# A change to a kernel

A Trainium2 kernel in raw Bass. Each change is traced through the code before it is run; then its result is given, and at the end why.

## The inputs

From the reference program:

~~~python
kernel_name = 'mk_xattn_seq_d2_seqx_r4_999e5a'
~~~

The reference program's inputs, by name, type and shape:

~~~text
x: float32 [1, 2048, 256]
ctx_768: float32 [1, 1601, 192]
L0_xattn_W_proj: float32 [192, 256]
L0_xattn_b_proj: float32 [256]
L0_xattn_g_state: float32 [256]
L0_xattn_beta_state: float32 [256]
L0_xattn_g_input: float32 [256]
L0_xattn_beta_input: float32 [256]
L0_xattn_g_out: float32 [256]
L0_xattn_beta_out: float32 [256]
L0_xattn_W_u: float32 [512, 256]
L0_xattn_b_u: float32 [256]
L0_xattn_W_r: float32 [512, 256]
L0_xattn_b_r: float32 [256]
L0_xattn_W_n: float32 [512, 256]
L0_xattn_b_n: float32 [256]
L1_xattn_ln1_g: float32 [256]
L1_xattn_ln1_b: float32 [256]
L1_xattn_ln2_g: float32 [256]
L1_xattn_ln2_b: float32 [256]
L1_xattn_ln3_g: float32 [256]
L1_xattn_ln3_b: float32 [256]
L1_xattn_sa_wq: float32 [256, 256]
L1_xattn_sa_bq: float32 [256]
L1_xattn_sa_wk: float32 [256, 256]
L1_xattn_sa_bk: float32 [256]
L1_xattn_sa_wv: float32 [256, 256]
L1_xattn_sa_bv: float32 [256]
L1_xattn_sa_wo: float32 [256, 256]
L1_xattn_sa_bo: float32 [256]
L1_xattn_ca_wq: float32 [256, 256]
L1_xattn_ca_bq: float32 [256]
L1_xattn_ca_wk: float32 [256, 192]
L1_xattn_ca_bk: float32 [256]
L1_xattn_ca_wv: float32 [256, 192]
L1_xattn_ca_bv: float32 [256]
L1_xattn_ca_wo: float32 [256, 256]
L1_xattn_ca_bo: float32 [256]
L1_xattn_mlp_w1: float32 [1024, 256]
L1_xattn_mlp_b1: float32 [1024]
L1_xattn_mlp_w2: float32 [256, 1024]
L1_xattn_mlp_b2: float32 [256]
~~~

## The kernel

This version passes the check below. Parts that the changes do not touch are left out, as marked.

~~~python
from contextlib import ExitStack
import numpy as np
import concourse.bass as bass
from concourse import mybir
F32 = mybir.dt.float32
F32R = mybir.dt.float32r
I32 = mybir.dt.int32
ALU = mybir.AluOpType
ACT = mybir.ActivationFunctionType
AX = mybir.AxisListType.X
P = 128
T = 2048
L = 1601
D = 256
CTX = 192
KC = CTX // 2
TILES = T // P
CHUNK = 512
CHUNKS = T // CHUNK
TPC = CHUNK // P
LT = -(-L // P)
LLAST = L - (LT - 1) * P
HEADS, HD = 16, 16
GROUPS = 4
GH = HEADS // GROUPS
GP = GROUPS // 2
HID = 4 * D
# ... lines 28 to 30 left out
NPART = 2
ROWS = 3 * HD
SROW = ROWS
NROW = ROWS + NPART
HALF = 64
LPAD = L + 3
QBLOCK = (0, 0, 1)
KBLOCK = (0, 1, 0)
HP = HEADS // 2
QLOADS = 2 * len(QBLOCK)
QSLOADS = QLOADS + 2
KLOADS = 2 * len(KBLOCK)
BOUND = 32.0 / SCALE
AMGM = 64.0
# ... lines 45 to 51 left out
ROWS1 = ["L1_xattn_sa_bv", "L1_xattn_sa_bo", "L1_xattn_ca_bo", "L1_xattn_mlp_b2"]
# ... lines 53 to 70 left out
class Map:
    def __init__(self, nc, start, end):
        self.nc, self.at, self.end = nc, start, end
    def region(self, nbytes):
        off = self.at
        self.at += -(-nbytes // 32) * 32
        assert self.at <= self.end, (self.at, self.end)
        return off
    def put(self, name, shape, dt, off):
        return self.nc.alloc_sbuf_tensor_at(name, shape, dt, offset=off)
    def new(self, name, shape, dt):
        return self.put(name, shape, dt, self.region(int(np.prod(shape[1:])) * 4))
class Chain:
    def __init__(self, eng, sem):
        self.eng, self.sem, self.base, self.n = eng, sem, 0, 0
# ... lines 86 to 98 left out
def build(nc, ctx, d, out):
    def sem(name):
        return ctx.enter_context(nc.semaphore(name))
# ... lines 102 to 107 left out
    X = m.new("X", [P, TILES, D], F32)
    small = m.new("small", [P, 256], F32)
    flag = m.new("flag", [1, 3], I32)
    oKST = m.region(HP * T * 4)
    oV = m.region(TILES * HEADS * 32 * 4)
    oQST = m.region(HP * CHUNK * 4)
    oP = m.region(4 * 2 * CHUNK * 4)
    oON = m.region(GROUPS * CHUNK * 4 + 2 * CHUNK * 4)
    oREC = m.region(CHUNK * 4)
    oWOP = m.region(GROUPS * D * 4)
    oXH = m.region(TPC * D * 4 + 2 * CHUNK * 4)
    Rp = m.new("Rp", [HEADS, NPART, CHUNK], F32)
    oW1 = m.region(2 * HID * 4)
    oSCR = m.region(8 * CHUNK * 4)
    stack = m.put("stack", [P, HP * T], F32, oKST)
    KST = [stack[:, 0:HP * n].rearrange("p (h n) -> p h n", h=HP) for n in (T, LPAD)]
# ... lines 124 to 129 left out
    REC = m.put("REC", [P, CHUNK], F32, oREC)
# ... lines 131 to 134 left out
    W2 = m.put("W2", [P, HID // P, D], F32, oKST + -(-HP * LPAD * 4 // 32) * 32)
    HIDT = m.put("HIDT", [P, HID // P, CHUNK], F32, oSCR)
    s = Map(nc, oSCR, m.at)
    SQ = s.new("SQ", [P, 2, CHUNK], F32)
# ... lines 139 to 167 stand in the diff
    E1 = m.put("E1", [P, D], F32, oWOP + D * 4)
    E2 = m.put("E2", [P, D], F32, oWOP + 2 * D * 4)
    PS = ctx.enter_context(nc.psum_tensor("PS", [P, 8, CHUNK], F32))
    flat = PS[:, :, :].rearrange("p b n -> p (b n)")
    qd = [nc.dram_tensor(f"q_parts_{a}", [NPART, D, T], F32, kind="Internal").ap() for a in range(2)]
    kd = [nc.dram_tensor(f"k_parts_{a}", [NPART, D, (T, L)[a]], F32, kind="Internal").ap() for a in range(2)]
    sd = [nc.dram_tensor(f"shift_{a}", [NPART, HEADS, T], F32, kind="Internal").ap() for a in range(2)]
    od = nc.dram_tensor("ones_rows", [NPART, HP * T], F32, kind="Internal").ap()
    vd = nc.dram_tensor("v_cross", [P, LT * HEADS * 32], F32, kind="Internal").ap()
    def col(name, c=0):
        i = 2 * COLS.index(name) + c
        return cols[:, i:i + 1]
    def row(name):
        if name in ROWS0:
            return rows0[:, ROWS0.index(name), :]
        return rows1[:, ROWS1.index(name), :]
    BRH, NEGM, NEGR, SUM0, RS0, STAT, AG, NVAR, NA, NB, NY, NI = 0, 2, 4, 6, 8, 10, 40, 50, 54, 58, 62, 66
    KM, KMT, NCF, QM, QMT, TB, FM, MX = 70, 80, 82, 84, 92, 94, 97, 128
    AGX, NYX = 192, 224
# ... lines 187 to 193 stand in the diff
        l0_scores l0_negmax l0_exp l0_pT l0_pT_taken l0_routed l0_hat l0_hatT l0_concat
        l0_gates l0_rtanh l0_ubiased l0_utanh l0_rps l0_candps l0_candz l0_cand l0_x1
        ln1_hat ln1_T ln1_taken qkv_unit v_unit_taken out_stored end_stored""".split()
    S = {n: sem(n) for n in names}
    s_ctx = [sem(f"ctx_loaded{i}") for i in range(len(pieces(L)))]
    s_xt = [sem(f"xt_loaded{i}") for i in range(2)]
    per = """scores exp pv heads paired decided sums sums_taken normed y y_taken hat hT hc unit unit_taken gelu mlp
        mlp_taken out_ready flag_row flag wop""".split()
    A = [{n: sem(f"{('self', 'cross')[a]}_{n}") for n in per} for a in range(2)]
# ... lines 203 to 209 stand in the diff
    KEYS = (T, L)
    def key_rows(a, kt):
        return min(P, KEYS[a] - kt * P)
    CK, SQK, CQ = 0, 2 * CHUNKS, 6 * CHUNKS
    def numbered(entries):
        out, u = [], 0
        for e in entries:
            out.append((None if e[0] in ("norm", "T", "shift") else u,) + e)
            u += e[0] not in ("norm", "T", "shift")
        return out
    pcs = pieces(L)
    stage1 = ([("tokF", n, w, mm) for n, w in pcs for mm in range(2)] + [("tokT", kt, 0, 0) for kt in range(LT)])
    for i, (n, w) in enumerate(pcs):
        stage1 += [("k", n, w, mm) for mm in range(2)]
# ... lines 224 to 239 stand in the diff
        if kind in ("k", "q"):
# ... lines 241 to 252 stand in the diff
    def wait_parts_stored(eng, n, kind=""):
        for mm in range(2):
            eng.wait_ge(S[f"{kind}parts_stored{mm}"], 16 * n)
    def events(a, first):
        NK = NKS[a]
# ... lines 258 to 281 left out
    def _(sp):
        sp.dma_start(WPJ[:], d["Wproj"].rearrange("(c p) n -> p c n", p=KC)).then_inc(S["wproj_loaded"], 16)
# ... lines 284 to 288 left out
        for i in range(len(ROWS0)):
            sp.dma_start(rows0[:, i, :], d["rows0"][i, :].partition_broadcast(P)).then_inc(S["const_loaded"], 16)
            if i == 0:
                for j, n in enumerate(("cak", "cav")):
                    sp.dma_start(CAKV[:, j], d[n].rearrange("(c p) n -> p c n", p=KC)).then_inc(S["cakv_loaded"], 16)
        sp.dma_start(headsum[:], d["headsum"]).then_inc(S["const_loaded"], 16)
        sp.dma_start(od, d["ones"]).then_inc(S["ones_copied"], 16)
        sp.dma_start(ident[:], d["ident"]).then_inc(S["const_loaded"], 16)
        sp.dma_start(spread[:], d["spread"]).then_inc(S["const_loaded"], 16)
        for i in range(2):
            sp.dma_start(XT[:, i], d["xT"].rearrange("(c p) t -> p c t", p=P)[:, :, i * P:(i + 1) * P]) \
                .then_inc(s_xt[i], 16)
        sp.dma_start(X[:], d["x"].rearrange("(n p) d -> p n d", p=P)).then_inc(S["x_loaded"], 16)
        for i, n in enumerate(("Wu", "Wr", "Wn")):
            sp.dma_start(W0[:, i], d[n].rearrange("(c p) n -> p c n", p=P)).then_inc(S["w0_loaded"], 16)
        for i in range(len(ROWS1)):
            sp.dma_start(rows1[:, i, :], d["rows1"][i, :].partition_broadcast(P)).then_inc(S["rows1_loaded"], 16)
# ... lines 306 to 316 stand in the diff
                for b, part in enumerate(QBLOCK):
                    rows = qd[a][part, g * GH * HD:(g + 1) * GH * HD, bass.ds(c * CHUNK, CHUNK)] \
                        .rearrange("(j two d) n -> two d j n", two=2, d=HD)
                    for odd in range(2):
                        at_ = odd * HALF + b * HD
                        sp.dma_start(QST[at_:at_ + HD, 2 * g:2 * g + 2, :], rows[odd]).then_inc(s_to, 16)
            def load_shift(c, g, s_to):
                rows = sd[a][:, g * GH:(g + 1) * GH, bass.ds(c * CHUNK, CHUNK)] \
                    .rearrange("r (j two) n -> two r j n", two=2)
                for odd in range(2):
                    sp.dma_start(QST[odd * HALF + SROW:odd * HALF + NROW, 2 * g:2 * g + 2, :], rows[odd]) \
# ... lines 328 to 353 stand in the diff
                sp.wait_ge(S["v_cross_stored"], 16)
                for g in range(GROUPS):
                    last = (CHUNKS - 1) * GROUPS * NKS[0] + (g + 1) * NKS[0]
# ... lines 357 to 359 left out
                    for b, part in enumerate(KBLOCK):
                        rows = kd[1][part, g * GH * HD:(g + 1) * GH * HD, :] \
                            .rearrange("(j two d) n -> two d j n", two=2, d=HD)
                        for odd in range(2):
                            at_ = odd * HALF + b * HD
                            sp.dma_start(KST[1][at_:at_ + HD, 2 * g:2 * g + 2, 0:L], rows[odd]) \
                                .then_inc(s_kst[1][g], 16)
                    load_q(0, g, s_qst[1][g])
                    load_shift(0, g, s_qst[1][g])
                    if g % 2:
                        sp.wait_ge(A[0]["pv"], last)
                        sp.dma_start(V[:, 0:LT, (g - 1) * GH:(g + 1) * GH, :],
                                     vd.rearrange("p (k h e) -> p k h e", k=LT, h=HEADS)
                                     [:, :, (g - 1) * GH:(g + 1) * GH, :]).then_inc(s_vst[g // 2], 16)
            def general(f):
                _, c0, n = DECIDES[f]
                sp.wait_ge(A[a]["flag"], decision(f)[2])
                bounded = sp.value_load(flag[0:1, f:f + 1], min_val=0, max_val=1)
                def one(c):
                    for g in range(GROUPS):
                        if g:
                            sp.wait_ge(G[f]["max"], (c * GROUPS + g) * GH * TPC)
                        load_q(c0 + c, g, G[f]["q"])
                    sp.wait_ge(G[f]["split"], c + 1)
# ... lines 384 to 406 left out
            else:
                sp.dma_start(W2[:], d["w2T"].rearrange("(c p) n -> p c n", p=P)).then_inc(S["w2_loaded"], 16)
# ... lines 409 to 412 left out
            sp.wait_ge(S["shift_stored"], 16 * CHUNKS * (a + 1))
# ... lines 414 to 423 left out
    def _(gp):
        gp.memset(V[:], 1.0).then_inc(S["v_cleared"], 1)
        def store_parts(u, dst, n, w, mm, place=None):
            buffer, stored, _ = part_buffer(u if place is None else place)
            gp.wait_ge(S["parts_ready"], u + 1)
            gp.sem_inc(S["pool_stepped"], 1)
            gp.dma_start(dst[:, mm * P:(mm + 1) * P, bass.ds(n, w)].rearrange("r p n -> p r n"),
                         buffer[:, :, 0:w]).then_inc(stored, 16)
        def store_shift(i, a, n):
            gp.wait_ge(S["shift_ready"], i + 1)
            gp.sem_inc(S["pool_stepped"], 1)
            gp.dma_start(sd[a][:, :, bass.ds(n, CHUNK)].rearrange("r h n -> h r n"), Rp[:]) \
                .then_inc(S["shift_stored"], 16)
        for i, (n, w) in enumerate(pieces(L)):
            for mm in range(2):
                store_parts(CK + 2 * i + mm, kd[1], n, w, mm)
# ... lines 440 to 446 stand in the diff
            store_shift(i, 0, i * CHUNK)
        with gp.Fori(0, CHUNKS) as c:
            for mm in range(2):
                store_parts(CQ + 2 * c + mm, qd[1], c * CHUNK, CHUNK, mm, CQ + mm)
            store_shift(CHUNKS + c, 1, c * CHUNK)
        with gp.Fori(0, CHUNKS - 1) as c:
            for tt in range(TPC):
                gp.wait_ge(A[1]["out_ready"], c * TPC + tt + 1)
                gp.sem_inc(S["pool_stepped"], 1)
                gp.dma_start(out[bass.ds((c * TPC + tt) * P, P), :], XH[:, tt, :]) \
                    .then_inc(S["out_stored"], 16)
        gp.wait_ge(S["out_stored"], 16 * (TILES - TPC))
    @block.scalar
    def _(act):
        act.wait_ge(S["cols_loaded"], 16)
        for c in range(2):
            act.mul(sm(BRH + c), col("L0_xattn_b_r", c), 0.5).then_inc(S["half_bias"], 1)
        act.wait_ge(S["half_bias"], 2)
        def split(u, bank, w, mm, bias):
            wait(act, S["parts_ready"], u - 1)
            buffer, stored, before = part_buffer(u)
            wait(act, stored, 16 * before)
            wait(act, S["norms"], u // 2)
            act.activation(buffer[:, 1, 0:w], PS[:, bank, 0:w], ACT.Identity, bias=bias)
            act.activation(buffer[:, 0, 0:w].bitcast(F32R), PS[:, bank, 0:w], ACT.Identity, bias=bias)
            act.activation(SQ[:, mm, 0:w], PS[:, bank, 0:w], ACT.Square, bias=bias).then_inc(S["squares"], 1)
        split_unit = CK
        for u, kind, n, w, mm in stage1:
            if kind == "tokF":
                act.wait_ge(S["ctx_unit"], u + 1)
                act.activation(tokF[:, mm, n:n + w], PS[:, u % 4, 0:w], ACT.Identity,
                               bias=col("L0_xattn_b_proj", mm)).then_inc(S["ctx_taken_act"], 1)
# ... lines 479 to 482 left out
        def h_taken(i):
            act.wait_ge(S["ln1_T"], i + 1)
            for c in range(2):
# ... lines 486 to 491 stand in the diff
                wait(act, S["l0_pT"], 4 * i)
                act.activation(PR[:], flat[:, 0:L], ACT.Exp, bias=sm(NEGM + par), scale=SCALE0,
                               accum_out=sm(SUM0 + par)).then_inc(S["l0_exp"], 1)
            if gates:
                act.wait_ge(S["l0_gates"], i - 1)
                wait(act, S["l0_rps"], i - 2)
                for c in range(2):
                    ins = act.activation(TR[:, c, :], PS[:, 7, c * P:(c + 1) * P], ACT.Tanh,
                                         bias=sm(BRH + c), scale=0.5)
                ins.then_inc(S["l0_rtanh"], 1)
            if exp:
                for k in range(4):
                    act.wait_ge(S["l0_pT"], 4 * i + k + 1)
                    if k < 3:
                        act.copy(PT[:, 4 * k:4 * k + 4, :].rearrange("p k q -> p (k q)"), PS[:, 4 + k % 2, :]) \
# ... lines 507 to 512 stand in the diff
                                             + 2 * [("L0_xattn_g_input", "L0_xattn_beta_input")]):
                    ins = act.activation(CF[:, 1 - par, k, :], PS[:, 4, k * P:(k + 1) * P], ACT.Identity,
                                         scale=col(g_, k % 2), bias=col(b_, k % 2))
                ins.then_inc(S["l0_concat"], 1)
            if gates:
                act.wait_ge(S["l0_ubiased"], i - 1)
                act.activation(TU[:], UZ[:], ACT.Tanh, scale=0.5).then_inc(S["l0_utanh"], 1)
                act.wait_ge(S["l0_candz"], i - 1)
# ... lines 521 to 541 stand in the diff
            def gelu(q):
                act.wait_ge(at["unit_taken"], HID // P * (q + 1))
                act.activation(HIDT[:], HIDT[:], ACT.Gelu).then_inc(at["gelu"], 1)
            def chunk(c, first):
                for t in range(steps):
                    kr = key_rows(a, t % NK)
                    for half in range(2):
                        h = (c * steps + t) * 2 + half
                        act.wait_ge(at["scores"], h + 1)
                        if half == 0:
                            wait(act, at["pv"], c * steps + t - 1)
                            if a == 1 and first and t < 2:
                                act.wait_ge(A[0]["pv"], CHUNKS * GROUPS * NKS[0] - 1 + t)
# ... lines 555 to 583 left out
    def _(pe):
        def norm(i, w, bank, halves=range(2)):
            pe.wait_ge(S["squares"], 2 * (i + 1))
            for mm in halves:
                ins = pe.matmul(PS[0:HEADS, bank, 0:w], headsum[:, mm, :], SQ[:, mm, 0:w],
                                start=(mm == 0), stop=(mm == 1))
            if 1 in halves:
                ins.then_inc(S["norms"], 1)
        pe.wait_ge(S["wproj_loaded"], 16)
        for u, kind, n, w, mm in stage1:
            if kind == "norm":
                if n == 0:
                    pe.wait_ge(S["const_loaded"], 16 * (3 + len(ROWS0)))
                wait(pe, S["norms_taken"], n)
                norm(n, w, 6)
                continue
            if u >= 4:
                pe.wait_ge(*taken(stage1, u - 4, 0))
# ... lines 602 to 605 left out
            bank = u % 4
# ... lines 607 to 619 left out
        pe.wait_ge(S["squares"], SQK)
        pe.wait_ge(S["norms_taken"], CHUNKS)
        pe.wait_ge(S["w0_loaded"], 48)
        def h_transposed(i, par):
            pe.wait_ge(S["ln1_hat"], i + 1)
# ... lines 625 to 632 stand in the diff
                    for c in range(2):
                        ins = pe.matmul(PS[:, b, 0:w], XT[:, par, c, :], tokF[:, c, n:n + w],
                                        start=(c == 0), stop=(c == 1))
                ins.then_inc(S["l0_scores"], 1)
            if routed:
                pe.wait_ge(S["l0_pT_taken"], 4 * i)
                wait(pe, S["l0_candz"], i - 2)
# ... lines 640 to 655 left out
            if scores:
                pe.wait_ge(S["l0_exp"], i + 1)
                for k in range(4):
                    if k >= 2:
                        pe.wait_ge(S["l0_pT_taken"], 4 * i + k - 1)
                    for kt in range(4 * k, min(4 * k + 4, LT)):
                        kr = key_rows(1, kt)
# ... lines 663 to 668 stand in the diff
                    pe.wait_ge(S["l0_pT_taken"], 4 * i + 3)
                for k in range(4):
# ... lines 671 to 676 stand in the diff
                    ins = pe.matmul(PS[:, 6, 0:D], RPS[:, c, :] if c < 2 else CF[:, par, c, :],
                                    W0[:, 2, c, :], start=(c == 0), stop=(c == 3))
                ins.then_inc(S["l0_candps"], 1)
            if norm1:
                if scores:
                    pe.wait_ge(S["l0_pT_taken"], 4 * i + 4)
                elif i == TILES:
                    pe.wait_ge(S["l0_pT_taken"], 4 * TILES)
# ... lines 685 to 726 stand in the diff
            def decide(f):
                row_ready = decision(f)[0]
                pe.wait_ge(A[DECIDES[f][0]]["flag_row"], row_ready)
# ... lines 730 to 736 stand in the diff
                bounded = pe.value_load(flag[0:1, f:f + 1], min_val=0, max_val=1)
                def one(c):
                    for g in range(GROUPS):
                        pe.wait_ge(G[f]["q"], 16 * QLOADS * (c * GROUPS + g + 1))
                        for j in range(GH):
                            for tt in range(TPC):
                                if g or j or tt:
                                    pe.wait_ge(G[f]["max"], (c * GROUPS + g) * GH * TPC + j * TPC + tt)
# ... lines 745 to 752 left out
                    pe.wait_ge(G[f]["max"], (c + 1) * GROUPS * GH * TPC)
                    for tt in range(TPC):
                        ins = pe.matmul(PS[0:HEADS, 4, tt * P:(tt + 1) * P], sm(MX + tt * HEADS, HEADS),
                                        ident[:], start=True, stop=True)
                    ins.then_inc(G[f]["rows"], 1)
# ... lines 758 to 765 stand in the diff
                    else:
                        with pe.Fori(0, n_chunks) as c:
                            one(c)
                    pe.wait_ge(G[f]["split"], n_chunks)
                    if f < 2:
                        pe.wait_ge(G[f]["q"], 16 * GROUPS * (QLOADS * n_chunks + QSLOADS))
                if f == 1:
                    pe.sem_inc(at["decided"], 1)
            decide(a)
            general(a)
            def scores(c, n, first):
                h = c * steps * 2 + n
                t, half = n // 2, n % 2
                g, kt = t // NK, t % NK
                kr = key_rows(a, kt)
# ... lines 781 to 786 stand in the diff
                    pe.wait_ge(s_qst[a][g], 16 * QSLOADS * (c + 1))
                wait(pe, at["exp"], h - 1 if n < 2 else h - 2)
                if a == 1 and first and n < 2:
                    pe.wait_ge(A[0]["exp"], 2 * CHUNKS * GROUPS * NKS[0] - 1 + n)
# ... lines 791 to 797 left out
            def pv(c, t):
                g, kt = t // NK, t % NK
# ... lines 800 to 803 left out
                if kt == 0:
                    wait(pe, at["heads"], c * GROUPS + g)
                    if a == 1 and c == 0 and g == 0:
                        pe.wait_ge(A[0]["heads"], CHUNKS * GROUPS)
# ... lines 808 to 946 left out
    def _(ve):
        ch = Chain(ve, S["dve_chain"])
# ... lines 949 to 961 left out
        def stats(src, i, link):
            ve.sem_inc(S["dve_stepped"], 1)
            link(ve.bn_stats(sm(STAT + 6 * i, 6), src))
            ve.sem_inc(S["dve_stepped"], 1)
            link(ve.bn_aggr(sm(AG + 2 * i, 2), sm(STAT + 6 * i, 6)))
        def two(dst, src, link):
            link(ve.tensor_copy(dst[0].bitcast(F32R), src))
            return ve.tensor_tensor(dst[1].bitcast(F32R), src, dst[0], ALU.subtract)
        def parts(i, w, mm):
            u = 2 * i + mm
            hi, lo = (PARTS[:, mm, r, 0:w] for r in range(NPART))
            ve.tensor_tensor(SQ[:, mm, 0:w], lo, lo, ALU.mult).then_inc(S["squares"], 1)
            ve.wait_ge(S["squares"], u + 1)
# ... lines 975 to 977 left out
        def lower_parts(u, w, mm):
            ve.wait_ge(S["squares"], u + 1)
# ... lines 980 to 988 stand in the diff
                ch(ve.tensor_reduce(sm(KMT + a, 1, HEADS), sm(KM + 4 * a, 4, HEADS), AX, ALU.max))
                ch(ve.tensor_scalar(sm(NCF + a, 1, HEADS), sm(KMT + a, 1, HEADS), -1.0 / (2 * AMGM), None,
                                    ALU.mult))
        def shift_rows(j):
            wait(ve, S["shift_stored"], 16 * j)
            two([Rp[:, r, :] for r in range(NPART)], R[:], ch).then_inc(S["shift_ready"], 1)
            ve.wait_ge(S["shift_ready"], j + 1)
        def q_norm(i, n, bank):
            ve.wait_ge(S["norms"], i + 1)
            ch(ve.tensor_scalar(R[:], PS[0:HEADS, bank, :], sm(NCF + 1, 1, HEADS), -AMGM / 2,
                                ALU.mult, ALU.add))
            ve.tensor_reduce(small[0:HEADS, bass.ds(QM + n, 1)], PS[0:HEADS, bank, :], AX, ALU.max) \
                .then_inc(S["norms_taken"], 1)
            ve.wait_ge(S["norms_taken"], i + 1)
            shift_rows(CHUNKS + n)
        def v_features(n, kr):
            return V[0:kr, n, :, :].rearrange("p (b r) (q e) -> p b (r q) e", r=2, e=HD)[:, :, 0:4:3, :]
        ve.wait_ge(S["const_loaded"], 16 * (3 + len(ROWS0)))
        split_unit, took = CK, 0
        for u, kind, n, w, mm in stage1:
# ... lines 1009 to 1013 left out
            if kind in ("tokT", "v"):
                ve.wait_ge(S["ctx_unit"], u + 1)
                kr = key_rows(1, n)
                if kind == "tokT":
                    ve.tensor_tensor(tokT[0:kr, n, :], PS[0:kr, u % 4, 0:D], row("L0_xattn_b_proj")[0:kr],
                                     ALU.add).then_inc(S["ctx_taken_dve"], 1)
                else:
                    if n == 0:
                        ve.wait_ge(S["v_cleared"], 1)
                    ve.tensor_tensor(v_features(n, kr), PS[0:kr, u % 4, 0:D].rearrange("p (b r e) -> p b r e", r=2, e=HD),
                                     row("L1_xattn_ca_bv")[0:kr].rearrange("p (b r e) -> p b r e", r=2, e=HD),
                                     ALU.add).then_inc(S["ctx_taken_dve"], 1)
                took += 1
        ve.wait_ge(S["ctx_taken_dve"], took)
        def x_stats():
            ve.wait_ge(S["x_loaded"], 16)
            for i in range(TILES):
                ins = ve.bn_stats(sm(96 + 6 * i, 6), X[:, i, :])
            ch(ins)
            for i in range(TILES):
# ... lines 1034 to 1039 stand in the diff
                ch(ve.tensor_reduce(sm(NEGR + par), flat[:, 0:L], AX, ALU.max, negate=True))
                ve.tensor_scalar(sm(NEGM + par), sm(NEGR + par), SCALE0, None, ALU.mult) \
                    .then_inc(S["l0_negmax"], 1)
# ... lines 1043 to 1053 left out
            if routed:
                ve.tensor_scalar(XHS[:, 1 - par, 1, :], E1[:], sm(AG + 2), sm(NY + 1), ALU.subtract, ALU.mult)
                ve.tensor_scalar(XHS[:, 1 - par, 0, :], X[:, bass.ds(i - 1, 1), :].rearrange("p o d -> p (o d)"),
                                 small[:, bass.ds(AGX + 2 * (i - 1), 1)], small[:, bass.ds(NYX + i - 1, 1)],
                                 ALU.subtract, ALU.mult).then_inc(S["l0_hat"], 1)
                ve.wait_ge(S["l0_hat"], i)
            if norm1:
                if not routed:
                    ve.wait_ge(S["ln1_T"], i - 5)
# ... lines 1063 to 1068 stand in the diff
                    .then_inc(S["l0_ubiased"], 1)
                ve.wait_ge(S["l0_ubiased"], i - 1)
                ch(ve.tensor_scalar(RPS[:], TR[:], 0.5, 0.5, ALU.mult, ALU.add))
                ve.tensor_tensor(RPS[:], RPS[:], CF[:, par, 0:2, :], ALU.mult).then_inc(S["l0_rps"], 1)
                ve.wait_ge(S["l0_rps"], i - 1)
            if finish:
# ... lines 1075 to 1077 left out
                ve.tensor_tensor(xt, E2[:], row("L0_xattn_beta_out"), ALU.add).then_inc(S["l0_x1"], 1)
                ve.wait_ge(S["l0_x1"], i - 2)
                stats(xt, 2, ch)
            if gates:
                ve.wait_ge(S["l0_candps"], i - 1)
                ve.tensor_tensor(CZ[:], PS[:, 6, 0:D], row("L0_xattn_b_n"), ALU.add) \
                    .then_inc(S["l0_candz"], 1)
                ve.wait_ge(S["l0_candz"], i - 1)
                ve.wait_ge(S["l0_cand"], i - 1)
                xt = X[:, bass.ds(i - 2, 1), :].rearrange("p o d -> p (o d)")
                ch(ve.tensor_tensor(E2[:], CD[:], xt, ALU.subtract))
                ch(ve.scalar_tensor_tensor(out=E2[:], in0=TU[:], scalar=1.0, in1=E2[:],
                                           op0=ALU.add, op1=ALU.mult))
# ... lines 1091 to 1135 stand in the diff
                _, c0, n = DECIDES[f]
                _, column_ready, made = decision(f)
                ve.wait_ge(S["norms_taken"], (3 + a) * CHUNKS if f != 1 else 4 * CHUNKS - 1)
# ... lines 1139 to 1146 left out
            def general(f):
                bounded = ve.value_load(flag[0:1, f:f + 1], min_val=0, max_val=1)
                gch = Chain(ve, G[f]["chain"])
                def one(c):
# ... lines 1151 to 1159 left out
                    ve.wait_ge(G[f]["rows"], c + 1)
                    two([Rp[:, r, :] for r in range(NPART)], PS[0:HEADS, 4, :], gch).then_inc(G[f]["split"], 1)
                    ve.wait_ge(G[f]["split"], c + 1)
# ... lines 1163 to 1197 left out
            def divide(c, g, half, a=a, at=at):
                u = c * GP + g // 2
                part = REC[:, half * D:(half + 1) * D]
# ... lines 1201 to 1309 left out
            before = ch.n
# ... lines 1311 to 1322 left out
def kernel(**inputs):
# ... lines 1324 to 1346 left out
        for half in range(2):
            headsum[p, half, 8 * half + p // HD] = 1.0
        spread[p ^ HD, p] = 1.0
    ones = _np.ones((NPART, HP * T), _np.float32)
# ... lines 1351 to 1361 left out
~~~

## The check

Each version is built for the chip and then run in the instruction-level simulator with its race detector on. The run must end, and the outputs must be finite and agree with the reference within bounds. A version can fail by a data race, a semaphore race, a deadlock, NaN or inf, wrong values, a read of memory that it has not written, or a refusal by the build. The simulator fills memory that was never written with NaN and refuses most reads of bytes that still belong to an earlier tile.

## Change 1, to the kernel above

~~~diff
--- before.py
+++ after.py
@@ -139,29 +139,30 @@
     PARTS = s.new("PARTS", [P, 2, NPART, CHUNK], F32)
     R = s.new("R", [HEADS, CHUNK], F32)
     CAWQ = s.new("CAWQ", [P, 2, D], F32)
-    NQ = m.put("NQ", [HEADS, CHUNKS, CHUNK], F32, oON)
-    KPARTS = m.put("KPARTS", [P, 2, NPART, CHUNK], F32, oON + CHUNKS * CHUNK * 4)
-    assert CHUNKS * CHUNK * 4 + 2 * NPART * CHUNK * 4 <= oXH - oON
+    NQ = [m.put(f"NQ{n}", [HEADS, CHUNK], F32, oQST + (5 + n) * CHUNK * 4 if n < CHUNKS - 1 else oON)
+          for n in range(CHUNKS)]
+    KPARTS = m.put("KPARTS", [P, 2, NPART, CHUNK], F32, oW1)
     hF = m.put("hF", [P, 2, T], F32, oP)
     SAW = m.put("SAW", [P, 3, 2, D], F32, oXH)
     s = Map(nc, oKST, oV)
     ctxT = s.new("ctxT", [KC, 2, L], F32)
+    WPJ = s.new("WPJ", [KC, 2, D], F32)
+    CAKV = s.new("CAKV", [KC, 2, 2, D], F32)
+    assert s.at >= oKST + 2 * T * 4
     tokF = s.new("tokF", [P, 2, L], F32)
     tokT = s.new("tokT", [P, LT, D], F32)
-    WPJ = s.new("WPJ", [KC, 2, D], F32)
-    CAKV = s.new("CAKV", [KC, 2, 2, D], F32)
     PR = s.new("PR", [P, L], F32)
     PT = s.new("PT", [P, LT, P], F32)
     rows0 = s.new("rows0", [P, len(ROWS0), D], F32)
-    s = Map(nc, oQST, oP)
+    s = Map(nc, oQST, oQST + 5 * CHUNK * 4)
     CF = s.new("CF", [P, 2, 4, P], F32)
     XT = s.new("XT", [P, 2, 2, P], F32)
-    XHS = s.new("XHS", [P, 2, 2, D], F32)
     RPS = s.new("RPS", [P, 2, P], F32)
     TR = s.new("TR", [P, 2, P], F32)
     TU = s.new("TU", [P, D], F32)
     W0 = m.put("W0", [P, 3, 4, D], F32, oON)
-    XH1 = m.put("XH1", [P, 2, D], F32, oW1)
+    XH1 = m.put("XH1", [P, 2, D], F32, oXH + 6 * D * 4)
+    XHS = m.put("XHS", [P, 2, 2, D], F32, oXH + 8 * D * 4)
     UZ = m.put("UZ", [P, D], F32, oREC)
     CZ = m.put("CZ", [P, D], F32, oREC + D * 4)
     CD = m.put("CD", [P, D], F32, oWOP)
@@ -187,7 +188,7 @@
     def sm(o, n=1, p=P):
         return small[0:p, o:o + n]
     names = """const_loaded x_loaded w0_loaded wproj_loaded cakv_loaded cols_loaded rows1_loaded
-        saw_loaded w1_loaded w2_loaded v_cleared ones_copied ones_loaded half_bias dve_chain dve_stepped
+        saw_loaded w1_loaded w2_loaded v_cleared ones_copied half_bias dve_chain dve_stepped
         pool_stepped ctx_unit ctx_taken_act ctx_taken_dve parts_ready parts_stored0 parts_stored1
         k_parts_stored0 k_parts_stored1 squares norms norms_taken shift_ready shift_stored
         v_cross_stored
@@ -203,7 +204,8 @@
     maxima = "q scores max rows split stored chain".split()
     G = [{n: sem(f"{f}_exact_{n}") for n in maxima} for f in ("self", "cross", "last")]
     DECIDES = ((0, 0, CHUNKS), (1, 0, CHUNKS - 1), (1, CHUNKS - 1, 1))
-    s_kst = [[sem(f"k_stack{a}_{g}") for g in range(GROUPS)] for a in range(2)]
+    s_kst = [[sem(f"k_stack0_0_{n}") for n in range(CHUNKS)] + [sem(f"k_stack0_{g}") for g in range(1, GROUPS)],
+             [sem(f"k_stack1_{g}") for g in range(GROUPS)]]
     s_vst = [sem(f"v_cross_loaded{g}") for g in range(GP)]
     s_qst = [[sem(f"q_stack{a}_{g}") for g in range(GROUPS)] for a in range(2)]
     NKS = (TILES, LT)
@@ -224,16 +226,21 @@
         stage1 += [("v", kt, 0, 0) for kt in range(LT * i // len(pcs), LT * (i + 1) // len(pcs))]
         stage1 += [("norm", i, w, 0)]
     stage1 = numbered(stage1)
-    stage3 = []
+    stage3, taken3 = [], []
     for n in range(CHUNKS):
-        stage3 += [("q", n * CHUNK, CHUNK, mm) for mm in range(2)]
-        if n == 0:
-            stage3 += [("T", i, 0, 0) for i in range(TILES - 2, TILES)]
-        stage3 += [("k", n * CHUNK, CHUNK, 0), ("norm", CHUNKS + 2 * n, CHUNK, 0), ("k", n * CHUNK, CHUNK, 1)]
         vs = [("v", kt, 0, 0) for kt in range(n * TPC, (n + 1) * TPC)]
-        k_norm_ = [("norm", CHUNKS + 2 * n + 1, CHUNK, 0)]
-        stage3 += vs + k_norm_ if n + 1 < CHUNKS else k_norm_ + [("shift", 0, 0, 0)] + vs
-    stage3 = numbered(stage3)
+        ks, qs = ([(kind, n * CHUNK, CHUNK, mm) for mm in range(2)] for kind in "kq")
+        norms = [("norm", CHUNKS + 2 * n + i, CHUNK, 0) for i in range(2)]
+        stage3.append([(10 * n + i,) + e for i, e in
+                       enumerate(ks + vs[:2] + qs[:1] + norms[:1] + qs[1:] + vs[2:] + norms[1:])])
+    counts = {"squares": 6 * CHUNKS - 4 * CHUNKS, "v_unit_taken": 0, "norms_taken": CHUNKS}
+    for e in sum(stage3, []):
+        name = {"v": "v_unit_taken", "norm": "norms_taken"}.get(e[1], "squares")
+        counts[name] += 1
+        taken3.append((S[name], counts[name]))
+    MIDDLE = 6
+    DENSE = {2 * TPC - 1: 0, 3 * TPC - 1: 1, 5 * TPC - 1: 3}
+    WITHIN = {TILES: stage3[2][:MIDDLE], TILES + 1: stage3[2][MIDDLE:]}
     def taken(plan, u, before):
         kinds = [e[1] for e in plan if e[0] is not None]
         kind = kinds[u]
@@ -241,12 +248,10 @@
             return S["squares"], before + sum(k in ("k", "q") for k in kinds[:u + 1])
         if kind == "tokF":
             return S["ctx_taken_act"], kinds[:u + 1].count("tokF")
-        if before:
-            return S["v_unit_taken"], kinds[:u + 1].count("v")
         return S["ctx_taken_dve"], sum(k in ("tokT", "v") for k in kinds[:u + 1])
     def part_buffer(u):
         i, mm = u // 2, u % 2
-        if CHUNKS <= i < 3 * CHUNKS and (i - CHUNKS) % 2:
+        if CHUNKS <= i < 3 * CHUNKS and (i - CHUNKS) % 2 == 0:
             return KPARTS[:, mm], S[f"k_parts_stored{mm}"], (i - CHUNKS) // 2
         n = i if i < CHUNKS else CHUNKS + (i - CHUNKS) // 2 if i < 3 * CHUNKS else i - CHUNKS
         return PARTS[:, mm], S[f"parts_stored{mm}"], n
@@ -306,11 +311,31 @@
         for i, n in enumerate(("saq", "sak", "sav")):
             sp.dma_start(SAW[:, i], d[n].rearrange("(c p) n -> p c n", p=P)).then_inc(S["saw_loaded"], 16)
         sp.dma_start(CAWQ[:], d["caq"].rearrange("(c p) n -> p c n", p=P)).then_inc(S["saw_loaded"], 16)
-        with sp.Fori(1, TILES // 2) as k:
-            for par in range(2):
-                sp.wait_ge(S["l0_scores"], 2 * k - 1 + par)
-                sp.dma_start(XT[:, par], d["xT"].rearrange("(c p) t -> p c t", p=P)
-                             [:, :, bass.ds((2 * k + par) * P, P)]).then_inc(s_xt[par], 16)
+        def load_ones(pairs, s_to):
+            for odd in range(2):
+                sp.dma_start(stack[odd * HALF + SROW:odd * HALF + NROW, pairs.start * T:pairs.stop * T],
+                             od[:, pairs.start * T:pairs.stop * T]).then_inc(s_to, 16)
+        def load_keys(g, cols_, s_to):
+            for b, part in enumerate(KBLOCK):
+                rows = kd[0][part, g * GH * HD:(g + 1) * GH * HD, cols_] \
+                    .rearrange("(j two d) n -> two d j n", two=2, d=HD)
+                for odd in range(2):
+                    at_ = odd * HALF + b * HD
+                    sp.dma_start(KST[0][at_:at_ + HD, 2 * g:2 * g + 2, cols_], rows[odd]).then_inc(s_to, 16)
+        def load_key_quarter(n):
+            wait_parts_stored(sp, n + 1, "k_")
+            load_keys(0, slice(n * CHUNK, (n + 1) * CHUNK), s_kst[0][n])
+        for i in range(2, TILES):
+            sp.wait_ge(S["l0_scores"], i - 1)
+            sp.dma_start(XT[:, i % 2], d["xT"].rearrange("(c p) t -> p c t", p=P)[:, :, i * P:(i + 1) * P]) \
+                .then_inc(s_xt[i % 2], 16)
+            if i == 2 * TPC + 2:
+                sp.wait_ge(S["ones_copied"], 16)
+                load_ones(range(0, 2), s_kst[0][0])
+                load_key_quarter(0)
+            if i == 3 * TPC + 2:
+                load_key_quarter(1)
+        load_key_quarter(2)
         for a in range(2):
             steps = GROUPS * NKS[a]
             def load_q(c, g, s_to):
@@ -328,26 +353,20 @@
                         .then_inc(s_to, 16)
             if a == 0:
                 sp.wait_ge(S["l0_x1"], TILES)
-                sp.wait_ge(S["ones_copied"], 16)
-                for odd in range(2):
-                    sp.dma_start(stack[odd * HALF + SROW:odd * HALF + NROW, :], od).then_inc(S["ones_loaded"], 16)
-                for n in range(CHUNKS):
-                    if n == 1:
-                        wait_parts_stored(sp, CHUNKS + 1)
-                        for g in range(GROUPS):
-                            load_q(0, g, s_qst[0][g])
-                    if n == CHUNKS - 1:
-                        sp.wait_ge(S["shift_stored"], 16)
-                        for g in range(GROUPS):
-                            load_shift(0, g, s_qst[0][g])
-                    wait_parts_stored(sp, n + 1, "k_")
-                    for b, part in enumerate(KBLOCK):
-                        rows = kd[0][part, :, n * CHUNK:(n + 1) * CHUNK] \
-                            .rearrange("(j two d) n -> two d j n", two=2, d=HD)
-                        for odd in range(2):
-                            at_ = odd * HALF + b * HD
-                            sp.dma_start(KST[0][at_:at_ + HD, :, n * CHUNK:(n + 1) * CHUNK], rows[odd]) \
-                                .then_inc(s_kst[0][n], 16)
+                wait_parts_stored(sp, CHUNKS + 1)
+                for g in range(2):
+                    load_q(0, g, s_qst[0][g])
+                sp.wait_ge(S["shift_stored"], 16)
+                for g in range(2):
+                    load_shift(0, g, s_qst[0][g])
+                load_key_quarter(CHUNKS - 1)
+                for g in range(1, GROUPS):
+                    load_ones(range(2 * g, 2 * g + 2), s_kst[0][CHUNKS + g - 1])
+                    load_keys(g, slice(0, T), s_kst[0][CHUNKS + g - 1])
+                sp.wait_ge(S["shift_stored"], 16 * CHUNKS)
+                for g in range(2, GROUPS):
+                    load_q(0, g, s_qst[0][g])
+                    load_shift(0, g, s_qst[0][g])
             else:
                 wait_parts_stored(sp, 2 * CHUNKS + 1)
                 sp.wait_ge(S["shift_stored"], 16 * (CHUNKS + 1))
@@ -440,7 +459,7 @@
         gp.wait_ge(S["ctx_taken_dve"], 2 * LT)
         gp.dma_start(vd, V[:, 0:LT].rearrange("p k h e -> p (k h e)")).then_inc(S["v_cross_stored"], 16)
         for i in range(CHUNKS):
-            for half, dst in enumerate((qd[0], kd[0])):
+            for half, dst in enumerate((kd[0], qd[0])):
                 for mm in range(2):
                     store_parts(SQK + 4 * i + 2 * half + mm, dst, i * CHUNK, CHUNK, mm)
         for i in range(CHUNKS):
@@ -486,6 +505,12 @@
                 ins = act.activation(hF[:, c, bass.ds(i * P, P)], PS[:, 5, (c + 1) * P:(c + 2) * P], ACT.Identity,
                                      scale=col("L1_xattn_ln1_g", c), bias=col("L1_xattn_ln1_b", c))
             ins.then_inc(S["ln1_taken"], 1)
+        def qkv(entries):
+            for u, kind, n, w, mm in entries:
+                if kind in ("k", "q"):
+                    act.wait_ge(S["qkv_unit"], u + 1)
+                    split(SQK + 4 * (n // CHUNK) + 2 * "kq".index(kind) + mm, u % 4, w, mm,
+                          col("L1_xattn_sa_b" + kind, mm))
         def l0(i, par, exp, routed, gates, norm1):
             if exp:
                 act.wait_ge(S["l0_negmax"], i + 1)
@@ -507,6 +532,7 @@
                             .then_inc(S["l0_pT_taken"], 1)
                     else:
                         act.copy(PT[0:LLAST, LT - 1, :], PS[0:LLAST, 5, 0:P]).then_inc(S["l0_pT_taken"], 1)
+            qkv(WITHIN.get(i, ()))
             if routed:
                 act.wait_ge(S["l0_hatT"], i)
                 for k, (g_, b_) in enumerate(2 * [("L0_xattn_g_state", "L0_xattn_beta_state")]
@@ -521,21 +547,10 @@
                 act.activation(CD[:], CZ[:], ACT.Tanh).then_inc(S["l0_cand"], 1)
             if norm1:
                 h_taken(i - 4)
-        for i in range(4):
-            l0(i, i % 2, True, i >= 1, i >= 2, False)
-        with act.Fori(2, TILES // 2) as k:
-            for par in range(2):
-                l0(2 * k + par, par, True, True, True, True)
-        for i in range(TILES, TILES + 2):
-            l0(i, i % 2, False, i < TILES + 1, True, True)
-        split_unit = SQK
-        for u, kind, n, w, mm in stage3:
-            if kind == "T":
-                h_taken(n)
-            if kind in ("k", "q"):
-                act.wait_ge(S["qkv_unit"], u + 1)
-                split(split_unit, u % 4, w, mm, col("L1_xattn_sa_b" + kind, mm))
-                split_unit += 1
+        for i in range(TILES + 4):
+            l0(i, i % 2, i < TILES, 1 <= i < TILES + 1, 2 <= i < TILES + 2, i >= 4)
+            if i in DENSE:
+                qkv(stage3[DENSE[i]])
         for a in range(2):
             NK, at = NKS[a], A[a]
             steps = GROUPS * NK
@@ -625,8 +640,28 @@
             for c in range(2):
                 ins = pe.transpose(PS[:, 5, (c + 1) * P:(c + 2) * P], XH1[:, par, c * P:(c + 1) * P], ident[:])
             ins.then_inc(S["ln1_T"], 1)
+        def qkv(entries):
+            for u, kind, n, w, mm in entries:
+                if u >= 4:
+                    pe.wait_ge(*taken3[u - 4])
+                if kind == "norm":
+                    norm(n, w, u % 4)
+                    pe.sem_inc(S["qkv_unit"], 1)
+                    continue
+                pe.wait_ge(S["ln1_taken"], (n + 1 if kind == "v" else n // P + TPC))
+                for c in range(2):
+                    if kind == "v":
+                        ins = pe.matmul(PS[:, u % 4, 0:D], hF[:, c, n * P:(n + 1) * P], SAW[:, 2, c, :],
+                                        start=(c == 0), stop=(c == 1))
+                    else:
+                        ins = pe.matmul(PS[:, u % 4, :], SAW[:, "qk".index(kind), c, mm * P:(mm + 1) * P],
+                                        hF[:, c, n:n + w], start=(c == 0), stop=(c == 1))
+                ins.then_inc(S["qkv_unit"], 1)
         def l0(i, par, turn, scores, routed, gates, norm1):
             if scores:
+                if i - 1 in DENSE:
+                    for u in range(10 * DENSE[i - 1] + 6, 10 * DENSE[i - 1] + 10):
+                        pe.wait_ge(*taken3[u])
                 pe.wait_ge(s_xt[par], 16 * (turn + 1))
                 wait(pe, S["l0_exp"], i)
                 for b, (n, w) in enumerate(pieces(L)):
@@ -663,6 +698,8 @@
                         ins = pe.transpose(PS[0:kr, 4 + k % 2, (kt % 4) * P:(kt % 4 + 1) * P],
                                            PR[:, kt * P:kt * P + kr], ident[:])
                     ins.then_inc(S["l0_pT"], 1)
+            if not gates or routed:
+                qkv(WITHIN.get(i, ()))
             if routed:
                 pe.wait_ge(S["l0_hat"], i)
                 if scores:
@@ -671,6 +708,8 @@
                     ins = pe.transpose(PS[:, 4, k * P:(k + 1) * P],
                                        XHS[:, 1 - par, k // 2, (k % 2) * P:(k % 2 + 1) * P], ident[:])
                 ins.then_inc(S["l0_hatT"], 1)
+            if gates and not routed:
+                qkv(WITHIN.get(i, ()))
             if gates:
                 pe.wait_ge(S["l0_rps"], i - 1)
                 for c in range(4):
@@ -685,42 +724,15 @@
                 else:
                     pe.wait_ge(S["ln1_taken"], i - 4)
                 h_transposed(i - 4, par)
-        for i in range(4):
-            l0(i, i % 2, i // 2, True, i >= 1, i >= 2, False)
-        with pe.Fori(2, TILES // 2) as k:
-            for par in range(2):
-                l0(2 * k + par, par, k, True, True, True, True)
-        for i in range(TILES, TILES + 2):
-            l0(i, i % 2, 0, False, i < TILES + 1, True, True)
-        pe.wait_ge(S["saw_loaded"], 64)
-        for u, kind, n, w, mm in stage3:
-            if kind == "T":
-                pe.wait_ge(S["ln1_taken"], n)
-                h_transposed(n, n % 2)
-                continue
-            if kind == "norm":
-                pe.wait_ge(S["norms_taken"], n)
-                norm(n, w, 6)
-                continue
-            if u == 0:
-                pe.wait_ge(S["l0_candz"], TILES)
-            if kind == "shift":
-                continue
-            if u >= 4:
-                pe.wait_ge(*taken(stage3, u - 4, SQK))
-            if kind == "q":
-                pe.wait_ge(S["ln1_taken"], n // P + TPC)
-            for c in range(2):
-                if kind == "v":
-                    ins = pe.matmul(PS[:, u % 4, 0:D], hF[:, c, n * P:(n + 1) * P], SAW[:, 2, c, :],
-                                    start=(c == 0), stop=(c == 1))
-                else:
-                    ins = pe.matmul(PS[:, u % 4, :], SAW[:, "qk".index(kind), c, mm * P:(mm + 1) * P],
-                                    hF[:, c, n:n + w], start=(c == 0), stop=(c == 1))
-            ins.then_inc(S["qkv_unit"], 1)
+        for i in range(TILES + 4):
+            if i == min(DENSE):
+                pe.wait_ge(S["saw_loaded"], 64)
+            l0(i, i % 2, i // 2, i < TILES, 1 <= i < TILES + 1, 2 <= i < TILES + 2, i >= 4)
+            if i in DENSE:
+                qkv(stage3[DENSE[i]])
         pe.wait_ge(S["squares"], CQ)
         pe.wait_ge(S["v_unit_taken"], TILES)
-        pe.wait_ge(S["ones_loaded"], 32)
+        pe.wait_ge(S["norms_taken"], 3 * CHUNKS)
         for a in range(2):
             NK, at = NKS[a], A[a]
             steps = GROUPS * NK
@@ -730,7 +742,8 @@
                 pe.matmul(PS[0:1, 7, 0:HEADS], sm(TB + f, 1, HEADS), ident[0:HEADS, 0:HEADS], start=True,
                           stop=True).then_inc(A[DECIDES[f][0]]["flag_row"], 1)
             def wait_k_stack(i):
-                pe.wait_ge(s_kst[a][i], 16 * KLOADS)
+                ones = 2 if a == 0 and i in (0, CHUNKS, CHUNKS + 1, CHUNKS + 2) else 0
+                pe.wait_ge(s_kst[a][i], 16 * (KLOADS + ones))
             def general(f):
                 n_chunks = DECIDES[f][2]
                 pe.wait_ge(at["flag"], decision(f)[2])
@@ -758,8 +771,8 @@
                 with pe.If(bounded < 1):
                     if f == 1:
                         pe.sem_inc(at["decided"], 1)
-                    for g in range(GROUPS):
-                        wait_k_stack(g)
+                    for i in range(len(s_kst[a])):
+                        wait_k_stack(i)
                     if f == 2:
                         pe.wait_ge(at["exp"], 2 * steps)
                         one(0)
@@ -781,6 +794,8 @@
                 if first and half == 0:
                     if a == 0 and g == 0 and kt % TPC == 0:
                         wait_k_stack(kt // TPC)
+                    if a == 0 and g > 0 and kt == 0:
+                        wait_k_stack(CHUNKS + g - 1)
                     if a == 1 and kt == 0:
                         wait_k_stack(g)
                 if kt == 0 and half == 0:
@@ -980,9 +995,9 @@
             hi, lo = (part_buffer(u)[0][:, r, 0:w] for r in range(NPART))
             ve.tensor_tensor(lo.bitcast(F32R), lo, hi, ALU.subtract).then_inc(S["parts_ready"], 1)
             ve.wait_ge(S["parts_ready"], u + 1)
-        def k_norm(i, a, n, w):
+        def k_norm(i, a, n, w, bank=6):
             ve.wait_ge(S["norms"], i + 1)
-            ve.tensor_reduce(sm(KM + 4 * a + n, 1, HEADS), PS[0:HEADS, 6, 0:w], AX, ALU.max) \
+            ve.tensor_reduce(sm(KM + 4 * a + n, 1, HEADS), PS[0:HEADS, bank, 0:w], AX, ALU.max) \
                 .then_inc(S["norms_taken"], 1)
             ve.wait_ge(S["norms_taken"], i + 1)
             if n == CHUNKS - 1:
@@ -1034,6 +1049,34 @@
                 ins = ve.bn_aggr(sm(AGX + 2 * i, 2), sm(96 + 6 * i, 6))
             ch(ins)
             rsqrt(TILES, ch, ag=AGX, y=sm(NYX, TILES), tmp=(128, 144, 160, 176))
+        def self_shift(c):
+            ch(ve.tensor_scalar(R[:], NQ[c][:], sm(NCF, 1, HEADS), -AMGM / 2, ALU.mult, ALU.add))
+            shift_rows(c)
+        def qkv(entries):
+            for u, kind, n, w, mm in entries:
+                if kind == "norm" and n % 2 == 0:
+                    c = (n - CHUNKS) // 2
+                    k_norm(n, 0, c, w, u % 4)
+                    if c == CHUNKS - 1:
+                        self_shift(0)
+                elif kind == "norm":
+                    c = (n - CHUNKS) // 2
+                    ve.wait_ge(S["norms"], n + 1)
+                    ch(ve.tensor_copy(NQ[c][:], PS[0:HEADS, u % 4, :]))
+                    ve.tensor_reduce(sm(QM + c, 1, HEADS), PS[0:HEADS, u % 4, :], AX, ALU.max) \
+                        .then_inc(S["norms_taken"], 1)
+                    ve.wait_ge(S["norms_taken"], n + 1)
+                elif kind == "v":
+                    ve.wait_ge(S["qkv_unit"], u + 1)
+                    if n == 0:
+                        ve.wait_ge(S["v_cross_stored"], 16)
+                        ve.wait_ge(S["rows1_loaded"], 16 * len(ROWS1))
+                    ve.tensor_tensor(v_features(n, P),
+                                     PS[:, u % 4, 0:D].rearrange("p (b r e) -> p b r e", r=2, e=HD),
+                                     row("L1_xattn_sa_bv").rearrange("p (b r e) -> p b r e", r=2, e=HD),
+                                     ALU.add).then_inc(S["v_unit_taken"], 1)
+                else:
+                    lower_parts(SQK + 4 * (n // CHUNK) + 2 * "kq".index(kind) + mm, w, mm)
         def l0(i, par, scores, routed, gates, finish, norm1):
             if scores:
                 ve.wait_ge(S["l0_scores"], i + 1)
@@ -1063,6 +1106,7 @@
                 ve.tensor_scalar(XH1[:, par, :], X[:, bass.ds(i - 4, 1), :].rearrange("p o d -> p (o d)"),
                                  sm(AG + 4), sm(NY + 2), ALU.subtract, ALU.mult).then_inc(S["ln1_hat"], 1)
                 ve.wait_ge(S["ln1_hat"], i - 3)
+            qkv(WITHIN.get(i, ()))
             if gates:
                 ve.wait_ge(S["l0_rtanh"], i - 1)
                 ve.tensor_tensor(UZ[:], PS[:, 7, D:2 * D], row("L0_xattn_b_u"), ALU.add) \
@@ -1091,45 +1135,10 @@
                 ch(ve.scalar_tensor_tensor(out=E2[:], in0=E2[:], scalar=0.5, in1=xt,
                                            op0=ALU.mult, op1=ALU.add))
                 stats(E2[:], 0, ch)
-        for i in range(4):
-            l0(i, i % 2, True, i >= 1, i >= 2, i >= 3, False)
-        per_tile = 27
-        before = ch.n
-        with ve.Fori(2, TILES // 2) as k:
-            for par in range(2):
-                ch.base, ch.n = before + (2 * k + par - 4) * per_tile, 0
-                l0(2 * k + par, par, True, True, True, True, True)
-                assert ch.n == per_tile, ch.n
-        ch.base, ch.n = 0, before + (TILES - 4) * per_tile
-        for i in range(TILES, TILES + 4):
-            l0(i, i % 2, False, i < TILES + 1, i < TILES + 2, i < TILES + 3, True)
-        def self_shift(c):
-            ch(ve.tensor_scalar(R[:], NQ[:, c, :], sm(NCF, 1, HEADS), -AMGM / 2, ALU.mult, ALU.add))
-            shift_rows(c)
-        split_unit = SQK
-        for u, kind, n, w, mm in stage3:
-            if kind == "shift":
-                self_shift(0)
-            if kind == "norm" and n % 2 == 1:
-                k_norm(n, 0, (n - CHUNKS) // 2, w)
-            elif kind == "norm":
-                c = (n - CHUNKS) // 2
-                ve.wait_ge(S["norms"], n + 1)
-                ch(ve.tensor_copy(NQ[:, c, :], PS[0:HEADS, 6, :]))
-                ve.tensor_reduce(sm(QM + c, 1, HEADS), PS[0:HEADS, 6, :], AX, ALU.max) \
-                    .then_inc(S["norms_taken"], 1)
-                ve.wait_ge(S["norms_taken"], n + 1)
-            if kind == "v":
-                ve.wait_ge(S["qkv_unit"], u + 1)
-                if n == 0:
-                    ve.wait_ge(S["v_cross_stored"], 16)
-                    ve.wait_ge(S["rows1_loaded"], 16 * len(ROWS1))
-                ve.tensor_tensor(v_features(n, P), PS[:, u % 4, 0:D].rearrange("p (b r e) -> p b r e", r=2, e=HD),
-                                 row("L1_xattn_sa_bv").rearrange("p (b r e) -> p b r e", r=2, e=HD),
-                                 ALU.add).then_inc(S["v_unit_taken"], 1)
-            if kind in ("k", "q"):
-                lower_parts(split_unit, w, mm)
-                split_unit += 1
+        for i in range(TILES + 4):
+            l0(i, i % 2, i < TILES, 1 <= i < TILES + 1, 2 <= i < TILES + 2, 3 <= i < TILES + 3, i >= 4)
+            if i in DENSE:
+                qkv(stage3[DENSE[i]])
         for a in range(2):
             NK, at = NKS[a], A[a]
             def decide(f):
~~~

### Trace

1. The hunks, in order.
- Layout: NQ becomes four tiles (slots 5, 6, 7 of oQST, and oON). KPARTS goes to oW1, XH1 to oXH+6144, XHS to oXH+8192, and WPJ/CAKV before tokF.
- Semaphores: `ones_loaded` goes; `s_kst[0]` gets seven entries.
- Plan: `stage3` becomes four lists of ten units, with `taken3`, `DENSE` and `WITHIN`. `part_buffer` parity flips.
- SP: XT loop unrolled; key quarters, ones and Q loads reordered.
- GpSimd: K stored before Q.
- ACT, PE, DVE: `qkv` mixed into `l0`; norms use bank `u % 4`; norms also do `pe.sem_inc(S["qkv_unit"], 1)`.
- PE: new `wait_k_stack` counts.

2. Space in oKST (65536 B). ctxT takes 12832, WPJ ends at 14880, CAKV at 18976, tokF at 31808, tokT at 45120, PR at 51552, PT at 58208, then rows0. The members are the same as before, so the total is unchanged. The early key loads write pairs 0 and 1, bytes 0 to 16384, inside ctxT, WPJ and CAKV. SP reaches them at i=10 after `l0_scores` >= 9, and PE read those three only in stage 1. This closes.

3. Space in oQST. CF 4096, XT 2048, RPS, TR and TU 1024 each end at 9216, under 10240. NQ0..2 fill 10240 to 16384. The first Q loads cover groups 0 and 1, bytes 0 to 8192. Groups 2 and 3 wait `shift_stored` >= 64, after all four shifts were read from NQ. The calls for shifts 1 to 3 are left out. NQ3 shares oON with W0, whose last use is i=17; NQ3 is written after i=19.

4. Does XHS overlap Rp? oXH has 4096+4096 B, so oXH+8192 is exactly Rp, 4096 B. XHS is last read by the i=16 transposes. Rp is first written by `self_shift(0)` in chunk 3 after i=19, behind a `norms` wait on later PE work. XH1 ends at oXH+8192 and starts where SAW's 6144 B end. KPARTS is 8192 B, exactly oW1. The W1 load line is left out, but it is not in the rewritten SP part. No overlap is live.

5. Part numbering. K of chunk c has units 8+4c and 9+4c, so i=4+2c is even and takes KPARTS; Q has 10+4c and 11+4c and takes PARTS, with before = 4+c. GpSimd uses the same order. `kd[0]` quarter n waits k_parts_stored 16(n+1), and the next store needs ACT's wait for the earlier one. The counts agree.

6. h availability. After i=7, `h_taken(3)` gives `ln1_taken`=4 and chunk 0 wants 4. After i=11, 8 of 8. At i=16, before its own norm1, 12 and chunk 2 wants 12. After i=19, 16. At i=18 PE takes the else branch and waits `ln1_taken` >= 14 before transposing tile 14. No shortage.

7. PSUM banks 0 to 3. Before chunk 0, PE has waited `l0_exp` >= 8, so DVE and ACT have read the scores. Unit 4 waits k0's squares, 9; unit 5 waits 10; units 6 and 7 wait the v counts 1 and 2; unit 8 waits squares 11; unit 9 waits `norms_taken` 5. Scores of tile 8 wait units 6 to 9, banks 2, 3, 0, 1. Chunk 2 lies at i=16 and 17, after the last scores. Consumer-to-producer reuse is covered.

8. Cycles? ACT's q0 split waits `norms` >= 5+2c; PE gives it after q0, needing squares 10+4c from both K units, with no later Q needed. At i=16 ACT does its gates tanh before `qkv`, PE made `l0_gates` before its `qkv`, and DVE gave `l0_hat` before its own. SP at i=10 waits for K chunk 0, and tiles 8 and 9 already have XT. At i=14, chunk 1 needs no tile above 11. No cycle shows.

9. Key semaphores. Index 0 gets two ones loads and six key loads; 1 to 3 get six; 4 to 6 get eight. `wait_k_stack` asks 16*(6+2) for 0, 4, 5, 6 and 96 for the others. All match.

10. Producer-to-consumer: `qkv_unit`. Projections increment it with `ins.then_inc(S["qkv_unit"], 1)` on the matmul. A norm attaches `norms` to its matmul and then does `pe.sem_inc(S["qkv_unit"], 1)`, a separate sequencer instruction. Can it overtake the preceding projection's increment? The Trainium skill, on PSUM, says such an increment is not a completion signal: the sequencer waits only for dispatch of prior engine instructions. So it can.

11. First case, q0 (u=4) then norm K (u=5). With q0 in flight the count is 4; the norm's increment can make 5 and meet ACT's `wait_ge(S["qkv_unit"], 5)`. `split` then waits `norms` >= 5, attached to a matmul after q0, and matmuls complete in order. ACT's data are ordered, yet the wait itself can be met by either increment.

12. Second case, v (u=8) then norm Q (u=9). DVE waits `qkv_unit` >= 9 for u=8. Norm Q waits `taken3[5]` (`norms_taken`) and squares 12, which name q1 and not unit 8. If both already hold, the norm matmuls are dispatched and `sem_inc` moves 8 to 9 with unit 8's matmul in flight. DVE then reads `PS[:, 0, 0:D]` with no other wait on unit 8. The same occurs at u=18, 28 and 38. Nothing printed orders this.

13. Could timing hide it? Squares 12 comes from ACT's work on q1, usually after unit 8 has finished, so values would probably be right. Order by timing is no order to a detector. The printed passing uses of `sem_inc` (`dve_stepped`, `pool_stepped`, `decided`) show no engine-attached increments on those semaphores, so they do not settle how the mix is treated.

14. Weighing: layout, counts, key loads and reuse close. What stays is `qkv_unit`, fed by both matmul completion and the PE sequencer, with waits at 5 and 9 that either can meet. It arises in the first dense chunk, ahead of any wrong value. If the simulator runs the increment in order behind matmul completion, the version passes; otherwise a semaphore race is reported. The forecast is the semaphore race, with real doubt over that model.

Verdict before the run: it fails with a semaphore race (chance of passing: 48 in 100).

### Result

The version failed with a semaphore race.

~~~text
SemaphoreRace: Activation (I-1411) waits for semaphore $151 qkv_unit >= 5, which can be met by PE (I-4762) (incremented it to 3), PE (I-4765) (incremented it to 4), PE (I-4769) (incremented it to 5) and also by PE (I-4762) (incremented it to 3), PE (I-4765) (incremented it to 4), PE (I-4774) (incremented it to 6): on hardware the wait may pass after either.
~~~

## Trying a fix

Steps 10 and 11 found it: increments to 3, 4 and 5 (I-4762, I-4765, I-4769) are units 2, 3 and 4; I-4774 is unit 5's separate `sem_inc`, able to stand in for q0. Removing it and counting projections alone repairs both ACT's and DVE's waits, step 12's included.

~~~diff
--- before.py
+++ after.py
@@ -239,4 +239,5 @@
         counts[name] += 1
         taken3.append((S[name], counts[name]))
+    made3 = np.cumsum([e[1] != "norm" for e in sum(stage3, [])]).tolist()
     MIDDLE = 6
     DENSE = {2 * TPC - 1: 0, 3 * TPC - 1: 1, 5 * TPC - 1: 3}
@@ -509,5 +510,5 @@
             for u, kind, n, w, mm in entries:
                 if kind in ("k", "q"):
-                    act.wait_ge(S["qkv_unit"], u + 1)
+                    act.wait_ge(S["qkv_unit"], made3[u])
                     split(SQK + 4 * (n // CHUNK) + 2 * "kq".index(kind) + mm, u % 4, w, mm,
                           col("L1_xattn_sa_b" + kind, mm))
@@ -647,5 +648,4 @@
                 if kind == "norm":
                     norm(n, w, u % 4)
-                    pe.sem_inc(S["qkv_unit"], 1)
                     continue
                 pe.wait_ge(S["ln1_taken"], (n + 1 if kind == "v" else n // P + TPC))
@@ -1068,5 +1068,5 @@
                     ve.wait_ge(S["norms_taken"], n + 1)
                 elif kind == "v":
-                    ve.wait_ge(S["qkv_unit"], u + 1)
+                    ve.wait_ge(S["qkv_unit"], made3[u])
                     if n == 0:
                         ve.wait_ge(S["v_cross_stored"], 16)
~~~

Only projection matmuls now raise `qkv_unit`, in order on one engine, so a later increment follows those counted. `made3` gives 5 at unit 4, 6 at unit 6, 8 at unit 8, 9 at unit 10 and 32 at unit 38, so no wait asks for a missing increment. Bank numbers and `taken3` still use `u`. The doubt is a second fault in the moved tiles or early key loads, hidden until now; the recounted parts favour a pass. Chance of passing: 72 in 100.

The patched version passed the check.

The pass confirms that matmul-only increments with `made3` counts clear the reported wait, and that no hidden fault in the moved tiles or key loads stops the check; the patched version was not run on a chip. This cures the fault and gives up no overlap or part of the change. DVE's v wait was mended in the same patch, so no run tested that line alone. The patch covers every printed increment of `qkv_unit` and every printed wait on it.

## Why change 1 failed

The deciding rule is from the Trainium skill's PSUM page: the sequencer waits only for dispatch, so a standalone increment is no completion signal for an earlier matmul that its engine has neither waited for nor drained. An increment that a wait does not count, but that is large enough to stand in for one it counts, is safe only if it is ordered after the wait or after the increments that the wait counts; unit 5's `sem_inc` is ordered neither after ACT's wait for 5 nor after the completion of q0's matmul. Before the change, `stage3` norms were not numbered and never touched `qkv_unit`.

On a chip, the named wait is backed by `split`'s wait on `norms` >= 5 before it reads PSUM, so its data stay ordered. The v unit u=8 has no such backing. That harm is possible by the page's rule, but not run.

The trace in hindsight. The forecast of failure was right, by the right cause. Steps 10 and 11 decided it. Step 14's doubt, whether the simulator would treat the increment as ordered behind matmul completion, is settled: it does not. Step 12's second case at u=8 is not named by the message, and the patched version lacks it. Step 13's remark that values would probably be right stays not run. Step 3 leaned on left-out shift calls and step 4 on the left-out W1 load. Neither bears on the fault.

To carry over. When a change numbers a new kind of unit into an existing completion counter, check that each increment that a wait does not count is ordered after that wait or after the increments it counts. A standalone `sem_inc` ordered after neither can stand in for a matmul still in flight; an increment attached to a later matmul on the same engine cannot, since matmuls complete in order.
